# A change to a kernel

A Trainium2 kernel in raw Bass. Each change is traced through the code before it is run; then its result is given, and at the end why.

## The inputs

The reference program's inputs, by name, type and shape:

~~~text
L0_attn_a_x: float32 [16, 256, 256]
L0_attn_a_Wq: float32 [256, 256]
L0_attn_a_Wk: float32 [256, 256]
L0_attn_a_Wv: float32 [256, 256]
L0_attn_a_Wo: float32 [256, 256]
L0_attn_b_Wq: float32 [16, 256]
L0_attn_b_Wk: float32 [16, 256]
L0_attn_b_Wog: float32 [256, 256]
L0_attn_b_Wig: float32 [256, 256]
L0_attn_b_g_weight: float32 [256]
L0_ffn_gate_cp: float32 [2033]
L0_ffn_up_cp: float32 [2033]
L0_ffn_down_cp: float32 [2033]
~~~

## The kernel

This version passes the check below. Parts that the changes do not touch are left out, as marked.

~~~python
from contextlib import ExitStack
import numpy as np
import concourse.bass as bass
from concourse import mybir
ACT = mybir.ActivationFunctionType
ALU = mybir.AluOpType
AX = mybir.AxisListType
F32 = mybir.dt.float32
F32R = mybir.dt.float32r
BF16 = mybir.dt.bfloat16
P = 128
B = 16
S = 256
D = 256
# ... lines 15 to 18 left out
DK = D // H
# ... lines 20 to 23 left out
INTER = 1024
MT = INTER // P
# ... lines 26 to 30 left out
NF = 42
NFX = 3 * NF
# ... lines 33 to 47 left out
HALF = 64
K_S = 3 * DK
K_ST = K_S + 2
# ... lines 51 to 55 left out
def spline_features():
# ... lines 57 to 66 left out
    rows = np.arange(n) // D
    base = 127 * (rows // 64) + 2 * (rows % 64) - FRONT
# ... lines 69 to 113 left out
def build(nc, x, a_wq, a_wk, a_wv, a_wo, b_wq, b_wk, b_wog, b_wig, g_weight, cpw_in, psi_in, feat_in, mom_in,
          starts, out):
    outer = ExitStack()
    with outer:
# ... lines 118 to 145 left out
        cst = sb("cst", [NFX, 2, MT, P], F32R)
# ... lines 147 to 190 left out
        with ExitStack() as ft:
            stk = sb("stk", [P, 2, MT, 2 * S], F32R, ft)
# ... lines 193 to 203 left out
            gT_lo = sb("gT_lo", [P, 2, CT, S], F32R, ft)
            junk = sb("junk", [P, D], F32, ft)
            ssq = sb("ssq", [P, TB], F32, ft)
            vs = sb("vs", [P, TB], F32, ft)
            rr = sb("rr", [P, TB], F32, ft)
        row = iter(range(3 * MT))
        def gwork(n, parts=P):
            r = next(row)
            for _ in range(n - 1):
                next(row)
            return spline[0:parts, r:r + n, :]
        gx0, gx1, am, rms, gact_o = (gwork(2) for _ in range(5))
        gx = (gx0, gx1)
        qk = gwork(2, GR)
        am = am.rearrange("p t k -> p (t k)")[:, 0:AM]
        qs, ks, dec = (gwork(2, GR) for _ in range(3))
        kt, dt, fq, fk = (gwork(1, GR)[:, 0] for _ in range(4))
        wdx = nc.dram_tensor("wdx", [INTER + 1, D], F32, kind="Internal").ap()
        fx = nc.dram_tensor("fx", [2, 3 * FROWS + P, 2 * S], F32, kind="Internal").ap()
        s_x = [sem(f"x_loaded{n}") for n in range(4)]
        s_wqk, s_wv, s_w = sem("wq_wk_loaded"), sem("wv_loaded"), sem("other_weights_loaded")
        w_in = (a_wq, a_wk, a_wv, a_wo, b_wog, b_wig)
        w_sem = (s_wqk, s_wqk, s_wv, s_w, s_w, s_w)
        s_cp, s_feat, s_mom = sem("control_points_loaded"), sem("features_loaded"), sem("moment_table_loaded")
        s_zero, s_zeros = sem("zeros_made"), sem("zeros_stored")
        s_momh, s_moml = sem("moment_table_high"), sem("moment_table_low")
        s_c, s_ch = sem("factors_made"), sem("factors_high")
        s_ct, s_ce = sem("factors_turned"), sem("factors_stored")
        s_wdn, s_wdx, s_wd = sem("down_rows_made"), sem("down_rows_stored"), sem("down_rows_loaded")
        s_wdh, s_wdl = sem("down_high"), sem("down_low")
        s_ident = sem("ident_made")
        s_const = sem("constants_made")
        s_ones, s_stack = sem("first_stack_rows_set"), sem("stack_rows_set")
        s_prep_ps, s_prep_hi, s_prep_lo = sem("prep_turned"), sem("prep_high"), sem("prep_low")
        s_gc, s_gload = sem("gla_constants_made"), sem("gla_constants_loaded")
        per = {}
        def counted(name, n):
            s = sem(name)
            per[s.name] = n
            return s
        a_bn, a_mv, a_ve = counted("a_bn", 2), counted("a_mv", 2), counted("a_ve", 1)
        a_xn = counted("a_xn", 2)
        a_xl = counted("a_xl", 1)
        a_qkl = counted("a_qkl", 2)
        a_mx = counted("a_mx", NP)
        a_m = counted("a_m", 4)
        a_mh, a_ml = counted("a_mh", 2), counted("a_ml", 2)
        a_rd, a_at = counted("a_rd", 2), counted("a_at", 2)
        a_atl = counted("a_atl", 1)
        a_res = counted("a_res", 1)
        by_dve = [a_bn, a_mv, a_ve, a_xn, a_xl, a_qkl, a_mx, a_m, a_mh, a_ml, a_rd, a_at, a_atl, a_res]
        a_rs, a_pm = counted("a_rs", 1), counted("a_pm", NP)
        by_pool = [a_rs, a_pm]
        a_xh, a_qkh = counted("a_xh", 1), counted("a_qkh", 2)
        a_v, a_e = counted("a_v", 1), counted("a_e", NP)
        a_o, a_ath = counted("a_o", 2), counted("a_ath", 1)
        by_act = [a_xh, a_qkh, a_v, a_e, a_o, a_ath]
        a_xT, a_qkp, a_vp = counted("a_xT", 1), counted("a_qkp", 2), counted("a_vp", 1)
        a_sp, a_mT, a_stp = counted("a_sp", NP), counted("a_mT", 2), counted("a_stp", NP)
        a_pv, a_ot, a_atT, a_y = counted("a_pv", NP), counted("a_ot", 2), counted("a_atT", 1), counted("a_y", 1)
        by_pe = [a_xT, a_qkp, a_vp, a_sp, a_mT, a_stp, a_pv, a_ot, a_atT, a_y]
        N_STACK = 6
        a_stk = [counted(f"a_stk{h}", 16 * N_STACK) for h in range(2)]
        a_md = [counted(f"a_md{h}", 64) for h in range(2)]
        passed_dve, passed_pool = sem("passed_dve"), sem("passed_pool")
        passed_act, passed_sp = sem("passed_act"), sem("passed_sp")
        s_out = sem("out_stored")
        def ffn_semaphores():
            f = Signals()
            def own(n, count):
                return counted(f"f_{n}", count)
            f.bn, f.mv, f.nm, f.ve = own("bn", 4), own("mv", 4), own("nm", 1), own("ve", 1)
            f.xl, f.ml = own("xl", CT), own("ml", 1)
            f.up, f.il, f.res = own("up", MT), own("il", MT), own("res", 2)
            f.dve = [f.bn, f.mv, f.nm, f.ve, f.xl, f.ml, f.up, f.il, f.res]
            f.rs, f.mr = own("rs", 1), own("mr", 1)
            f.pool = [f.rs, f.mr]
            f.xn, f.xh, f.mh = own("xn", 4), own("xh", CT), own("mh", 1)
            f.si, f.ih = own("si", MT), own("ih", MT)
            f.act = [f.xn, f.xh, f.mh, f.si, f.ih]
# ... lines 284 to 291 stand in the diff
            f = Signals()
            def own(n, count=1):
                return counted(f"g_{n}", count)
            f.bn, f.mv, f.nm, f.ve, f.xl = own("bn", 2), own("mv", 2), own("nm"), own("ve"), own("xl")
            f.sf, f.rc, f.sb, f.qd, f.kd = own("sf"), own("rc", 2), own("sb"), own("qd"), own("kd")
            f.am, f.vs = own("am"), own("vs")
            f.dve = [f.bn, f.mv, f.nm, f.ve, f.xl, f.sf, f.rc, f.sb, f.qd, f.kd, f.am, f.vs]
            f.rs, f.mr = own("rs"), own("mr")
            f.rr, f.mu, f.res = own("rr"), own("mu", 2), own("res")
            f.pool = [f.rs, f.mr, f.rr, f.mu, f.res]
            f.xn, f.xh, f.gh, f.qs, f.kt, f.ks = own("xn", 2), own("xh"), own("gh"), own("qs"), own("kt"), own("ks")
            f.dt, f.de = own("dt"), own("de")
            f.wh, f.sq, f.rm, f.gs = own("wh"), own("sq", 2), own("rm", 2), own("gs")
            f.act = [f.xn, f.xh, f.gh, f.qs, f.kt, f.ks, f.dt, f.de, f.wh, f.sq, f.rm, f.gs]
            f.xT, f.qk, f.xw, f.ap, f.gi, f.o = own("xT"), own("qk"), own("xw"), own("ap"), own("gi"), own("o", 2)
            f.pe = [f.xT, f.qk, f.xw, f.ap, f.gi, f.o]
            return f
        g_ = gla_semaphores()
        def lead(eng, owned):
            for s in owned:
                eng.sem_inc(s, LEAD * per[s.name])
        def upto(s, b, k):
            return per[s.name] * (b + LEAD) + k
        def mm3(pe, dst, l_hi, l_lo, r_hi, r_lo, first, last):
            pe.matmul(dst, l_hi, r_hi, start=first, stop=False)
            pe.matmul(dst, l_hi, r_lo, start=False, stop=False)
            return pe.matmul(dst, l_lo, r_hi, start=False, stop=last)
        x_t = x.rearrange("b (t p) c -> p (b t) c", p=P)
        out_t = out.rearrange("b (t p) c -> p (b t) c", p=P)
        bank_y4 = bank_y[:, :].rearrange("p (t h w) -> p t h w", t=TB, h=HH)
        def run_periods(eng, period):
            period(0, 0, 0, prev=False)
            for b in range(1, B - 3):
                period(b, b // 2, b % 2)
            period(B - 3, B // 2 - 2, 1, nxt3=False)
            period(B - 2, B // 2 - 1, 0, nxt2=False, nxt3=False)
            period(B - 1, B // 2 - 1, 1, nxt=False, nxt2=False, nxt3=False)
        PAIRS = B // 2
        READY = (4, 7, 10)
        def group(n, after):
            return READY.index(n - after) if n - after in READY else None
        def run_pairs(period):
            def run(eng):
                period(0, 0, prev=False)
                with eng.Fori(0, PAIRS // 2 - 2) as j:
                    period(2 * j + 1, 1)
                    period(2 * j + 2, 0)
                period(PAIRS - 3, 1, nxt3=False)
                period(PAIRS - 2, 0, nxt2=False, nxt3=False)
                period(PAIRS - 1, 1, nxt=False, nxt2=False, nxt3=False)
            return run
        def run_gla(eng, period):
            period(0, 0, prev=False, prev2=False)
            period(1, 1, prev2=False)
            for n in range(2, B - 3):
                period(n, n % 2)
            period(B - 3, 1, nxt3=False)
            period(B - 2, 0, nxt3=False, nxt2=False)
            period(B - 1, 1, nxt3=False, nxt2=False, nxt=False)
            period(B, 0, nxt3=False, nxt2=False, nxt=False, cur=False)
        def rms_of(n):
            return rms if n < B - 1 else gx1
        def gate_of(n):
            return gact_o if n < B - 1 else gx0
        def load_weight(eng, n):
            eng.dma_start(wnat[:, n], w_in[n].rearrange("(o p) c -> p o c", p=P)).then_inc(w_sem[n], 16)
        def stack_rows(eng, u, h, r):
            for a in range(2):
                src = slice(HALF * a, HALF * a + HALF)
                rows = slice(HALF * a + DK * r, HALF * a + DK * r + DK)
                slots = slice(2 * r, 2 * r + 2) if r < 2 else slice(0, 4, 3)
                to, of = stack[rows, u, h].bitcast(F32), stage[src, h, slots, :].bitcast(F32)
                if r < 2:
                    to, of = to.rearrange("p i k s -> p i (k s)"), of.rearrange("p k s -> p (k s)")
                eng.dma_start(to, of).then_inc(a_stk[h], 16)
        def max_row(eng, u, h, a, n):
            row = HALF * a + K_S + n
            eng.dma_start(stack[row:row + 1, u, h, :, 0, :].bitcast(F32),
                          mrow[PR * a:PR * a + PR, h, n, :].bitcast(F32)).then_inc(a_md[h], 16)
        def out_bank(u, q):
            return ((bank_o, bank_y)[q][:, :], pair_b[:, q, :])[1 - u]
        block = outer.enter_context(nc.Block())
        @block.sync
        def _(sp):
            sp.dma_start(X[:, 0:TB, :], x_t[:, 0:TB, :]).then_inc(s_x[0], 16)
            load_weight(sp, 0)
            load_weight(sp, 2)
            sp.dma_start(X[:, TB:2 * TB, :], x_t[:, TB:2 * TB, :]).then_inc(s_x[1], 16)
            load_weight(sp, 3)
            sp.dma_start(X[:, 2 * TB:4 * TB, :], x_t[:, 2 * TB:4 * TB, :]).then_inc(s_x[2], 16)
            lead(sp, a_stk + a_md + f_.sp)
            def stack_half(b, u, h):
                sp.wait_ge(a_qkh, upto(a_qkh, b, h + 1))
                sp.sem_inc(passed_sp, 1)
                sp.wait_ge(a_qkl, upto(a_qkl, b, h + 1))
                sp.sem_inc(passed_sp, 1)
                sp.wait_ge(a_stp, upto(a_stp, b - 2, 4 * h + 4))
                for r in range(3):
                    stack_rows(sp, u, h, r)
            def max_rows(b, u, h):
                sp.wait_ge(a_ml, upto(a_ml, b, h + 1))
                for a in range(2):
                    for n in range(2):
                        max_row(sp, u, h, a, n)
            sp.wait_ge(s_ones, 1)
            sp.wait_ge(s_stack, 1)
            for b in range(2):
                if b:
                    sp.wait_ge(s_stack, 3)
                for h in range(2):
                    if b and h:
                        sp.wait_ge(a_ml, upto(a_ml, 0, 1))
                        for n in range(2):
                            max_row(sp, 0, 0, 0, n)
                    sp.wait_ge(a_qkh, upto(a_qkh, b, h + 1))
                    sp.wait_ge(a_qkl, upto(a_qkl, b, h + 1))
                    for r in range(2):
                        stack_rows(sp, b, h, r)
            sp.dma_start(cpw[:, :, :, :].rearrange("p w m k -> p (w m k)"), cpw_in).then_inc(s_cp, 16)
            sp.dma_start(flat[:, 14 * D:14 * D + MT * NF * WIN], psi_in).then_inc(s_cp, 16)
            sp.dma_start(mom[:, :, :], mom_in).then_inc(s_mom, 16)
            def store_down():
                sp.wait_ge(s_wdn, 5)
                sp.dma_start(wdx[0:INTER].rearrange("(n p) d -> p n d", p=P),
                             wdn[:, :, :, 0:D].rearrange("p q h d -> p (q h) d")).then_inc(s_wdx, 16)
                sp.dma_start(wdx[INTER:INTER + 1], wdn[0:1, 0, 0, 0:D]).then_inc(s_wdx, 16)
            def load_down(groups):
                sp.wait_ge(s_wdx, 32)
                for k in groups:
                    sp.dma_start(wd_lo[8 * k:8 * k + 8, :, :].bitcast(F32),
                                 wdx[64 * k + 1:64 * k + 65].rearrange("(m j) d -> j m d", j=8)).then_inc(s_wd, 16)
            def period(b, j, u, prev=True, nxt=True, nxt2=True, nxt3=True):
                if b < B - 4:
                    ahead = bass.ds(TB * (b + 4), TB)
                    sp.dma_start(X[:, ahead, :], x_t[:, ahead, :]).then_inc(s_x[3], 16)
                max_rows(b, u, 1)
                if nxt2:
                    stack_half(b + 2, u, 0)
                if nxt and not nxt2:
                    load_down(range(KG // 2))
                if nxt:
                    max_rows(b + 1, 1 - u, 0)
                if nxt2:
                    stack_half(b + 2, u, 1)
                if b in (1, 2):
                    sp.wait_ge(s_zero, 1)
                    sp.dma_start(copies[b - 1, :, D, :].rearrange("v (p k) -> v p k", k=32),
                                 zeros[48 * (b - 1):48 * b, :]).then_inc(s_zeros, 16)
                if b == 3:
                    sp.wait_ge(s_c, 24)
                    sp.dma_start(feat.rearrange("p r c -> p (r c)"), feat_in).then_inc(s_feat, 16)
                if b == 8:
                    store_down()
                if nxt and not nxt2:
                    f1_write_x(0, 0)
                    f1_write_moments(0, 0)
                    load_down(range(KG // 2, KG))
            copies = fx[:, 0:3 * FROWS, :].rearrange("u (v q) t -> u v q t", q=FROWS)
            def ffn(base, store, first):
                def write(u, slot, at, n, landed):
                    sp.dma_start(copies[u, 0:2, at:at + n, :].rearrange("v p t -> p v t"),
                                 fs[0:n, :, slot, :].bitcast(F32)).then_inc(landed, 16)
# ... lines 454 to 484 stand in the diff
                sp.dma_start(out_t[:, bass.ds(2 * TB * g, 2 * TB), :],
                             X[:, bass.ds(2 * TB * g, 2 * TB), :]).then_inc(s_out, 16)
            def load_gla_constants():
                sp.wait_ge(a_res, upto(a_res, B - 1, 1))
                sp.dma_start(gw_row[:, :], g_weight.rearrange("(o c) -> o c", o=1).to_broadcast([P, D])
                             ).then_inc(s_gload, 16)
                sp.dma_start(win[:, :, :], starts).then_inc(s_gload, 16)
            f1_write_x, f1_write_moments, f1_read, run_f1 = ffn(0, lambda g: None, load_gla_constants)
            f2_write_x, f2_write_moments, f2_read, run_f2 = ffn(PAIRS, store, lambda: None)
            run_periods(sp, period)
# ... lines 495 to 510 stand in the diff
                sp.wait_ge(f_.res, upto(f_.res, 2 * PAIRS - 1, h + 1))
                tok = slice(TB * (B - 2 + h), TB * (B - 1 + h))
                sp.dma_start(out_t[:, tok, :], X[:, tok, :]).then_inc(s_out, 16)
            sp.wait_ge(s_out, 16 * (PAIRS + 1))
        @block.gpsimd
        def _(pool):
            pool.memset(ident[:, :], 0.0).then_inc(s_ident, 1)
            pool.wait_ge(s_ident, 1)
            pool.affine_select(out=ident[:, :], in_=ident[:, :], compare_op=ALU.not_equal, fill=1.0, base=0,
                               pattern=[[-1, P]], channel_multiplier=1).then_inc(s_ident, 1)
            pool.wait_ge(s_ident, 2)
            pool.tensor_copy(ident16[:, :], ident[:, :]).then_inc(s_ident, 1)
            pool.memset(half_neg[:, :], -0.5).then_inc(s_const, 1)
            lead(pool, by_pool + f_.pool + g_.pool)
            def ones_rows(u, a):
                rows = slice(HALF * a + 2 * DK, HALF * a + HALF)
                pool.memset(stack[rows, u, :, :, 1].bitcast(F32), 1.0).then_inc(s_stack, 1)
                pool.wait_ge(s_stack, 2 * u + a)
            def rstd(b, u):
                pool.wait_ge(a_ve, upto(a_ve, b, 1))
                pool.tensor_tensor(rs[:, u, :], ve[:, u, :], half_neg[:, 0:TB], ALU.pow).then_inc(a_rs, 1)
            def mask(b, p):
                pool.wait_ge(a_e, upto(a_e, b, p + 1))
                pool.sem_inc(passed_pool, 1)
                diag = prob[:, p % 4, :, 0:2 * P].rearrange("p h (t q) -> p h t q", t=2)
                pool.affine_select(out=diag, in_=diag, compare_op=ALU.is_ge, fill=0.0, base=0,
                                   pattern=[[0, 2], [0, 2], [1, P]], channel_multiplier=-1).then_inc(a_pm, 1)
            def factor_piece(n):
                w, k = divmod(n, 8)
                if n == 0:
                    pool.wait_ge(s_cp, 32)
                    pool.wait_ge(s_prep_ps, 7)
                else:
                    pool.wait_ge(s_c, n)
                if k < 4:
                    m = slice(2 * k, 2 * k + 2)
                    pool.tensor_tensor(prod[:, m], psi[:, m], cpw[:, w, m].rearrange("p m (o k) -> p m o k", o=1)
                                       .to_broadcast([P, 2, NF, WIN]), ALU.mult).then_inc(s_c, 1)
                elif k < 6:
                    m = slice(4 * (k - 4), 4 * (k - 4) + 4)
                    pool.tensor_tensor(prod[:, m, :, 0:3], prod[:, m, :, 0:3], prod[:, m, :, 3:6],
                                       ALU.add).then_inc(s_c, 1)
                elif k == 6:
                    pool.tensor_tensor(prod[:, :, :, 0], prod[:, :, :, 0], prod[:, :, :, 1], ALU.add).then_inc(s_c, 1)
                else:
                    dst = cx[:, w, :, 0].bitcast(F32) if w < 2 else cd[:, :, :]
                    pool.tensor_tensor(dst, prod[:, :, :, 0], prod[:, :, :, 2], ALU.add).then_inc(s_c, 1)
            def low_factors(w):
                pool.wait_ge(s_ch, w + 1)
                pool.tensor_tensor(cx[:, w, :, 2], cx[:, w, :, 0].bitcast(F32), cx[:, w, :, 1].bitcast(F32),
                                   ALU.subtract).then_inc(s_c, 1)
            pool.wait_ge(s_const, 1)
            ones_rows(0, 1)
            rstd(0, 0)
            pool.memset(quarter[:, :], 0.25).then_inc(s_const, 1)
            pool.memset(V[:, :, :, :, DK:DK + 1], 1.0).then_inc(s_const, 1)
            pool.memset(V[:, :, :, :, DK + 1:32], 0.0).then_inc(s_const, 1)
            rstd(1, 1)
            pool.memset(causal_neg[:, :, :, :], 0.0).then_inc(s_const, 1)
            pool.wait_ge(s_const, 5)
            for n in range(2):
                i = pool.affine_select(out=causal_neg[:, n], in_=causal_neg[:, n], compare_op=ALU.is_ge,
                                       fill=NEG, base=HALF * n, pattern=[[-HALF, 2], [1, P]],
                                       channel_multiplier=-1)
            i.then_inc(s_const, 1)
            pool.wait_ge(s_const, 6)
            ones_rows(1, 0)
            ones_rows(1, 1)
            rstd(2, 0)
            pool.memset(zeros[:, :], 0.0).then_inc(s_zero, 1)
            def period(b, j, u, prev=True, nxt=True, nxt2=True, nxt3=True):
                for p in range(NP):
                    mask(b, p)
                    if 4 <= NP * b + p < 28:
                        factor_piece(NP * b + p - 4)
                    if NP * b + p in (28, 29):
                        low_factors(p - 4)
                    if p == 4 and nxt3:
                        rstd(b + 3, 1 - u)
                    if p == 4 and nxt2 and not nxt3:
# ... lines 591 to 620 left out
            def g_residual(n):
# ... lines 622 to 626 left out
                pool.sem_inc(passed_pool, 1)
# ... lines 628 to 662 left out
        def _(pe):
# ... lines 664 to 706 left out
            def scores(b, u, p, both=False):
# ... lines 708 to 712 left out
                for t, at_col in ((1, 0), (0, S)):
                    for n in range(2):
                        rows = slice(HALF * n, HALF * n + K_S)
                        pe.matmul(dst[:, n, at_col:at_col + S], stack[rows, u, h, p % PR, 0, P * t:P * t + P],
                                  stack[rows, u, h, p % PR, 1, :], start=(t == 1), stop=False,
                                  tile_position=(HALF * n, 0))
                return dst
            def hide_future(dst):
                for half in range(2):
                    for n in range(2):
                        rows = slice(HALF * n, HALF * n + HALF)
                        blocks = dst[:, n, P:3 * P].rearrange("p (b k) -> p b k", b=2)
                        keys = ident16[rows, rows].rearrange("p (o k) -> p o k", o=1).to_broadcast([HALF, 2, HALF])
                        i = pe.matmul(blocks[:, :, HALF * half:HALF * half + HALF], causal_neg[rows, n, half, :],
                                      keys, start=False, stop=half == 1, tile_position=(HALF * n, 0))
# ... lines 728 to 733 left out
            def shifted(b, u, p):
# ... lines 735 to 738 left out
                for t, at_col in ((1, 0), (0, S)):
                    for n in range(2):
                        rows = slice(HALF * n, HALF * n + K_ST)
                        i = pe.matmul(pair_a[:, n, at_col:at_col + S], stack[rows, u, h, p % PR, 1, P * t:P * t + P],
                                      stack[rows, u, h, p % PR, 0, :], start=True, stop=True,
# ... lines 744 to 782 left out
            def turn_factors(n):
                w, half = divmod(n, 2)
                pe.wait_ge(s_c, 25 + w)
                for k in range(4):
                    i = pe.transpose(factor_bank[n % 2][0:NFX, P * k:P * k + P],
                                     cx[:, w, 4 * half + k].rearrange("p c f -> p (c f)").bitcast(F32), ident[:, :])
                i.then_inc(s_ct, 1)
            def turn_down(half):
                for k in range(4):
                    i = pe.transpose(factor_bank[half][0:NF, P * k:P * k + P], cd[:, 4 * half + k, :], ident[:, :])
                i.then_inc(s_ct, 1)
            def down_rows(n):
                half, c = divmod(n, 2)
# ... lines 796 to 798 left out
                for k in range(4):
                    i = pe.matmul(factor_bank[n % 2][:, P * k:P * k + P], feat[:, 4 * half + k, P * c:P * c + P],
                                  cdT[:, 4 * half + k, :], start=True, stop=True)
# ... lines 802 to 880 left out
                        f1_turn(0, 0, bank_t)
                    if p == 2 and prev:
                        pe.wait_ge(a_at, upto(a_at, b - 1, 1))
                        turn_o(b - 1, 1)
                    if p == 3:
                        if nxt2:
                            pe.wait_ge(a_xl, upto(a_xl, b + 2, 1))
                            pe.wait_ge(a_res, upto(a_res, b - 2, 1))
                            pe.wait_ge(a_qkl, upto(a_qkl, b + 1, 2))
                            proj_qk(b + 2, u, 0)
                        if nxt and not nxt2:
                            pe.wait_ge(a_res, upto(a_res, b - 2, 1))
                            pe.wait_ge(a_qkl, upto(a_qkl, b + 1, 2))
                            f1_turn(0, 1, bank_p)
                            pe.wait_ge(f_.xl, upto(f_.xl, 0, 1))
                        if prev:
                            pe.wait_ge(a_ml, upto(a_ml, b, 2))
                            turn_att(b - 1)
                    if p == 4 and nxt:
                        pe.wait_ge(a_at, upto(a_at, b - 1, 2))
                        proj_v(b + 1, 1 - u)
                    if p == 5:
                        if nxt2:
                            pe.wait_ge(a_qkl, upto(a_qkl, b + 2, 1))
                            proj_qk(b + 2, u, 1)
                        if nxt and not nxt2:
                            f1_moments(0, bank_p)
                        if nxt:
                            pe.wait_ge(a_ml, upto(a_ml, b, 2))
                            pe.wait_ge(a_atl, upto(a_atl, b - 1, 1))
                            turn_max(b + 1, 0)
                    if p == 6:
                        if nxt:
                            pe.wait_ge(a_v, upto(a_v, b + 1, 1))
                        else:
                            pe.wait_ge(a_at, upto(a_at, b - 1, 2))
                        turn_o(b, 0)
                    if p == 7 and prev:
                        if nxt2:
                            pe.wait_ge(a_qkl, upto(a_qkl, b + 2, 2))
                        elif nxt:
                            pe.wait_ge(f_.ml, upto(f_.ml, 0, 1))
                        pe.wait_ge(a_res, upto(a_res, b - 2, 1))
                        proj_out(b - 1)
                    if not nxt:
                        if p == 0:
                            pe.wait_ge(a_mx, upto(a_mx, B - 1, NP))
                        if p in (1, 5):
                            if p == 5:
                                pe.wait_ge(f_.ml, upto(f_.ml, 1, 1))
                            for c in range(CT):
                                f1_turn(1 + p // 4, c, pair_b[:, c, :])
                        if p == 3:
                            f1_moments(1, pair_b[:, 0, :])
            run_attention = period
            def ffn(base, ahead, tail, first):
                def turn_in(g, c, dst):
                    pe.wait_ge(f_.xn, upto(f_.xn, base + g, 4))
                    for t in range(2 * TB):
                        i = pe.transpose(dst[:, P * t:P * t + P], xr[:, t, P * c:P * c + P],
                                         ident[:, :])
                    i.then_inc(f_.xT, 1)
                def moments(g, dst):
                    pe.wait_ge(s_moml, 1)
                    pe.wait_ge(f_.xl, upto(f_.xl, base + g, CT))
                    for c in range(CT):
                        i = mm3(pe, dst[:, :], mom_hi[:, c, :], mom_lo[:, c, :], fs[:, 0, c, :], fs[:, 1, c, :],
                                c == 0, c == CT - 1)
                    i.then_inc(f_.mp, 1)
                def down(g, m):
                    pe.wait_ge(f_.il, upto(f_.il, base + g, m + 1))
                    for t in range(2 * TB):
                        if m == 0 and t % TB == 0:
                            pe.wait_ge(f_.res, upto(f_.res, base + g - 1, 1 + t // TB))
                        tok = slice(P * t, P * t + P)
                        dst = (bank_o, bank_y)[t // TB][:, D * (t % TB):D * (t % TB) + D]
                        i = mm3(pe, dst, in_hi[:, m % LAG, tok], in_lo[:, m % LAG, tok], wd_hi[:, m, :], wd_lo[:, m, :],
                                m == 0 and t % TB == 0, m == MT - 1 and t % TB == TB - 1)
                        if m == MT - 1 and t == TB - 1:
                            i.then_inc(f_.dp, 1)
# ... lines 961 to 968 stand in the diff
                        pe.wait_ge(f_.up, upto(f_.up, base + g, m - 1))
                        pe.matmul(pair_b[:, m % 2, :], cst[:, 1, m, :], stk[0:NFX, u, m, :], start=True,
                                  stop=True).then_inc(f_.upp, 1)
                        if not prev:
                            first(m)
                        if m == BEHIND and nxt2:
                            moments(g + 2, bank_t)
                        if m == MT - 1 and nxt3:
                            pe.wait_ge(f_.ml, upto(f_.ml, base + g + 2, 1))
                            turn_in(g + 3, 0, bank_t)
                            turn_in(g + 3, 1, bank_p)
                        if m >= BEHIND or prev:
                            down(g if m >= BEHIND else g - 1, (m - BEHIND) % MT)
                        if nxt and not nxt2:
                            ahead(m)
                        if not nxt:
                            tail(m)
                def run():
                    run_pairs(period)(pe)
                    for m in range(MT - BEHIND, MT):
                        down(PAIRS - 1, m)
                return turn_in, moments, run
            def g_turn(n, u, dst=bank_t):
                pe.wait_ge(g_.xn, upto(g_.xn, n, 2))
                pe.wait_ge(g_.xl, upto(g_.xl, n - 1, 1))
                for c in range(CT):
                    for t in range(TB):
                        i = pe.transpose(dst[:, S * c + P * t:S * c + P * t + P], gx[u][:, t, P * c:P * c + P],
                                         ident[:, :])
                i.then_inc(g_.xT, 1)
            def g_project(n, u):
                pe.wait_ge(g_.xl, upto(g_.xl, n, 1))
                pe.wait_ge(g_.qs, upto(g_.qs, n - 1, 1))
                pe.wait_ge(g_.kt, upto(g_.kt, n - 1, 1))
                for w in range(2):
                    for c in range(CT):
                        i = mm3(pe, bank_p[0:GR, S * w:S * w + S], wqk_hi[:, w, c, :], wqk_lo[:, w, c, :],
                                gT_hi[:, u, c, :], gT_lo[:, u, c, :], c == 0, c == CT - 1)
                i.then_inc(g_.qk, 1)
            def g_products(n):
                pe.wait_ge(g_.kd, upto(g_.kd, n, 1))
                pe.wait_ge(g_.qd, upto(g_.qd, n, 1))
                pe.wait_ge(g_.am, upto(g_.am, n - 1, 1))
                for at, rows, k, q in ((0, GR, 0, 0), (P, CROSS, 0, 1), (2 * P, GR, 1, 1)):
                    k, q = slice(P * k, P * k + P), slice(P * q, P * q + P)
                    i = pe.matmul(pair_a[:, 0, at:at + P], qk[0:rows, 1, k], qk[0:rows, 0, q], start=True, stop=True)
                i.then_inc(g_.ap, 1)
            def g_values(n, u):
                pe.wait_ge(g_.xl, upto(g_.xl, n, 1))
                pe.wait_ge(g_.wh, upto(g_.wh, n - 1, 1))
                for t in range(TB):
                    for c in range(CT):
                        tok = slice(P * t, P * t + P)
                        i = mm3(pe, pair_a[:, 1, D * t:D * t + D], gT_hi[:, u, c, tok], gT_lo[:, u, c, tok],
                                wog[0][:, c, :], wog[1][:, c, :], c == 0, c == CT - 1)
                i.then_inc(g_.xw, 1)
            def g_gate_in(n, u):
                pe.wait_ge(g_.rm, upto(g_.rm, n - 2, 2))
                pe.wait_ge(g_.gs, upto(g_.gs, n - 2, 1))
                for q in range(TB):
                    tok = slice(P * q, P * q + P)
                    for c in range(CT):
                        i = mm3(pe, out_bank(u, q)[:, D:2 * D], gT_hi[:, u, c, tok], gT_lo[:, u, c, tok],
                                wig[0][:, c, :], wig[1][:, c, :], c == 0, False)
                i.then_inc(g_.gi, 1)
            def g_output(n, u):
                pe.wait_ge(g_.gh, upto(g_.gh, n, 1))
                pe.wait_ge(g_.wh, upto(g_.wh, n, 1))
                pe.wait_ge(g_.am, upto(g_.am, n, 1))
                for q in range(TB):
                    for part in range(2):
                        cols = slice(D * part, D * part + D)
                        for t in range(q + 1):
                            tok = slice(P * (q + t), P * (q + t) + P)
                            i = pe.matmul(out_bank(u, q)[:, cols], am[:, tok], val[:, u, t, cols], start=False,
                                          stop=part == 1 and t == q)
                    i.then_inc(g_.o, 1)
            def gla():
                g_values(0, 0)
                def period(n, u, prev2=True, prev=True, cur=True, nxt=True, nxt2=True, nxt3=True):
# ... lines 1049 to 1114 left out
        def _(act):
# ... lines 1116 to 1168 left out
            def store_factors(n):
                w, half = divmod(n, 2)
                act.wait_ge(s_ct, n + 1)
                act.activation(cst[:, w, 4 * half:4 * half + 4, :],
                               factor_bank[n % 2][0:NFX, :].rearrange("p (m k) -> p m k", m=4), ACT.Copy).then_inc(s_ce, 1)
            def store_down(half):
                act.wait_ge(s_ct, 5 + half)
                act.activation(cdT[:, 4 * half:4 * half + 4, :],
                               factor_bank[half][0:NF, :].rearrange("p (m k) -> p m k", m=4),
                               ACT.Copy).then_inc(s_ce, 1)
            def spread_rows(n):
                half, c = divmod(n, 2)
                blocks = slice(4 * half, 4 * half + 4)
# ... lines 1182 to 1191 left out
            def high_down(n):
                act.wait_ge(s_wd, 256)
                rows = slice(2 * n, 2 * n + 2)
                act.activation(wd_hi[:, rows, :], wd_lo[:, rows, :].bitcast(F32), ACT.Copy).then_inc(s_wdh, 1)
# ... lines 1196 to 1275 left out
            def ffn(base, ahead, tail, first):
                def normalise4(g, tiles=range(2 * TB)):
                    act.wait_ge(f_.mr, upto(f_.mr, base + g, 1))
                    act.wait_ge(f_.xT, upto(f_.xT, base + g - 1, CT))
                    act.sem_inc(passed_act, 1)
# ... lines 1281 to 1283 left out
                def high_x(g, c, src):
                    act.wait_ge(f_.xT, upto(f_.xT, base + g, c + 1))
                    act.wait_ge(f_.xw, upto(f_.xw, base + g - 1, 64))
                    act.activation(fs[:, 0, c, :], src[:, :], ACT.Copy).then_inc(f_.xh, 1)
                def high_moments(g, src):
                    act.wait_ge(f_.mp, upto(f_.mp, base + g, 1))
                    act.wait_ge(f_.mw, upto(f_.mw, base + g - 1, 32))
# ... lines 1291 to 1333 left out
            def g_norm(n, u):
# ... lines 1335 to 1337 left out
                act.sem_inc(passed_act, 1)
# ... lines 1339 to 1354 left out
            def g_decays(n, u):
                act.wait_ge(g_.dt, upto(g_.dt, n, 1))
                for rows, cut in (((0, 32), P), ((32, CROSS), 0), ((NEAR[0], GR), 64)):
                    to, of = dec[rows[0]:rows[1], u], dt[rows[0]:rows[1]]
# ... lines 1359 to 1362 left out
            def g_high_values(n, u):
                act.wait_ge(g_.xw, upto(g_.xw, n, 1))
# ... lines 1365 to 1451 left out
        def _(dve):
            dve.memset(stack[2 * DK:HALF, 0, :, :, 1].bitcast(F32), 1.0).then_inc(s_ones, 1)
            lead(dve, by_dve + f_.dve + g_.dve)
            def stats(b, u):
# ... lines 1456 to 1458 left out
                dve.sem_inc(passed_dve, 1)
# ... lines 1460 to 1630 left out
            def low_down(n):
                dve.wait_ge(s_wdh, n + 1)
                rows = slice(2 * n, 2 * n + 2)
                dve.tensor_tensor(wd_lo[:, rows, :], wd_lo[:, rows, :].bitcast(F32), wd_hi[:, rows, :].bitcast(F32),
                                  ALU.subtract).then_inc(s_wdl, 1)
            def ffn(base, ahead, tail, first):
# ... lines 1637 to 1639 left out
                def mean_rest(g):
                    dve.wait_ge(f_.bn, upto(f_.bn, base + g, 4))
                    dve.sem_inc(passed_dve, 1)
# ... lines 1643 to 1660 left out
                def gated(g, m):
                    dve.wait_ge(f_.upp, upto(f_.upp, base + g, m + 1))
# ... lines 1663 to 1705 left out
            def g_stats(n, u):
# ... lines 1707 to 1709 left out
                dve.sem_inc(passed_dve, 1)
# ... lines 1711 to 1819 left out
def kernel(**inputs):
# ... lines 1821 to 1832 left out
    rows = np.stack([spline_rows(m) % INTER for m in range(MT)], axis=1)
    first = 127 * (rows // 64) + 2 * (rows % 64)
# ... lines 1835 to 1844 left out
~~~

## The check

Each version is built for the chip and then run in the instruction-level simulator with its race detector on. The run must end, and the outputs must be finite and agree with the reference within bounds. A version can fail by a data race, a semaphore race, a deadlock, NaN or inf, wrong values, a read of memory that it has not written, or a refusal by the build. The simulator fills memory that was never written with NaN and refuses most reads of bytes that still belong to an earlier tile.

## Change 1, to the kernel above

~~~diff
--- before.py
+++ after.py
@@ -284,8 +284,9 @@
             f.xT, f.mp = own("xT", CT), own("mp", 1)
             f.gp, f.upp, f.dp = own("gp", MT), own("upp", MT), own("dp", MT + 1)
             f.pe = [f.xT, f.mp, f.gp, f.upp, f.dp]
-            f.xw, f.mw, f.ld = own("xw", 64), own("mw", 32), own("ld", 16 * MT)
-            f.sp = [f.xw, f.mw, f.ld]
+            f.xw, f.mw = own("xw", 64), own("mw", 32)
+            f.ld = [own(f"ld{half}", 8 * MT) for half in range(2)]
+            f.sp = [f.xw, f.mw] + f.ld
             return f
         f_ = ffn_semaphores()
         def gla_semaphores():
@@ -454,31 +455,35 @@
                     sp.dma_start(copies[u, 2, at:at + n, :], fs[0:n, 0, slot, :].bitcast(F32)).then_inc(landed, 16)
                 def write_x(g, u):
                     sp.wait_ge(f_.xl, upto(f_.xl, base + g, CT))
-                    sp.wait_ge(f_.ld, upto(f_.ld, base + g - 2, 16 * MT))
+                    for half in range(2):
+                        sp.sem_inc(passed_sp, 1)
+                        sp.wait_ge(f_.ld[half], upto(f_.ld[half], base + g - 2, 8 * MT))
                     for c in range(CT):
                         write(u, c, P * c, P, f_.xw)
                 def write_moments(g, u):
                     sp.wait_ge(f_.ml, upto(f_.ml, base + g, 1))
                     write(u, CT, 2 + 2 * FSTEP, P - 2, f_.mw)
-                def read(g, u):
+                def read(g, u, half):
                     sp.wait_ge(f_.xw, upto(f_.xw, base + g, 64))
                     sp.wait_ge(f_.mw, upto(f_.mw, base + g, 32))
-                    sp.wait_ge(f_.upp, upto(f_.upp, base + g - 1, 1))
-                    for m in range(MT):
+                    sp.sem_inc(passed_sp, 1)
+                    sp.wait_ge(f_.upp, upto(f_.upp, base + g - 2, MT // 2 * (half + 1)))
+                    for m in range(MT // 2 * half, MT // 2 * (half + 1)):
                         at = 2 + KG * m
                         rows = fx[u, at:at + 9 * FSTEP, :].rearrange("(r q) t -> r q t", q=FSTEP)[:, 0:NB, :]
-                        sp.dma_start(stk[0:NFX, u, m, :].bitcast(F32), rows).then_inc(f_.ld, 16)
+                        sp.dma_start(stk[0:NFX, u, m, :].bitcast(F32), rows).then_inc(f_.ld[half], 16)
                 def period(g, u, prev=True, nxt=True, nxt2=True, nxt3=True):
                     if nxt2 and prev:
                         write_x(g + 2, u)
-                    if nxt:
-                        read(g + 1, 1 - u)
+                    if nxt and prev:
+                        read(g + 1, 1 - u, 1)
                     if prev:
                         store(g - 1)
                     else:
                         first()
                     if nxt2:
                         write_moments(g + 2, u)
+                        read(g + 2, u, 0)
                 return write_x, write_moments, read, run_pairs(period)
             def store(g):
                 sp.wait_ge(f_.res, upto(f_.res, g + PAIRS, 2))
@@ -495,16 +500,22 @@
             f1_write_x(1, 1)
             sp.wait_ge(s_zeros, 32)
             sp.wait_ge(a_stp, upto(a_stp, B - 2, NP))
-            f1_read(0, 0)
+            for half in range(2):
+                f1_read(0, 0, half)
             f1_write_moments(1, 1)
             f1_write_x(2, 0)
             sp.wait_ge(a_stp, upto(a_stp, B - 1, NP))
+            for half in range(2):
+                f1_read(1, 1, half)
             run_f1(sp)
             f2_write_x(0, 0)
             f2_write_moments(0, 0)
-            f2_read(0, 0)
+            for half in range(2):
+                f2_read(0, 0, half)
             f2_write_x(1, 1)
             f2_write_moments(1, 1)
+            for half in range(2):
+                f2_read(1, 1, half)
             f2_write_x(2, 0)
             run_f2(sp)
             for h in range(2):
@@ -961,8 +972,9 @@
                     i.then_inc(f_.dp, 1)
                 def period(g, u, prev=True, nxt=True, nxt2=True, nxt3=True):
                     for m in range(MT):
-                        if m == 0:
-                            pe.wait_ge(f_.ld, upto(f_.ld, base + g, 16 * MT))
+                        if m % (MT // 2) == 0:
+                            landed = f_.ld[m // (MT // 2)]
+                            pe.wait_ge(landed, upto(landed, base + g, 8 * MT))
                         pe.wait_ge(f_.si, upto(f_.si, base + g, m - 1))
                         pe.matmul(pair_a[:, m % 2, :], cst[:, 0, m, :], stk[0:NFX, u, m, :], start=True,
                                   stop=True).then_inc(f_.gp, 1)
~~~

### Trace

1. The diff, hunk by hunk.
- `ffn_semaphores`: the single `f.ld` (16·MT = 128 per group) becomes `f.ld[0]` and `f.ld[1]`, 8·MT = 64 per group each; `f.sp` lists both.
- `write_x`: two waits, one for each half of group g−2, each preceded by `sem_inc(passed_sp, 1)`. This guards `fx[u]`.
- `read(g, u, half)`: four loads into `stk[0:NFX, u, m, :]`. The wait changes from `upp` of g−1, count 1, to `upp` of g−2, count 4 or 8.
- `period` on SP: reads half 1 of g+1 if `prev`, and half 0 of g+2 at the end.
- Prologues of both FFN runs: groups 0 and 1 are read in full.
- PE `period`: waits at m = 0 on `ld[0]` and at m = 4 on `ld[1]`.

2. Counts. With MT = 1024/128 = 8, a half is four DMAs of 16, so 64, which is 8·MT. `own("ld0", 64)` registers `per` by name, and `lead(sp, a_stk + a_md + f_.sp)` still receives a flat list. The counts agree. One extra semaphore is added; the total cannot be counted from the printed lines.

3. Which loads happen. The f1 prologue reads groups 0 and 1 whole. Period 0: `prev` is false, so no half 1; `write_moments(2, 0)`, then `read(2, 0, 0)`. Period 1: `write_x(3, 1)`, `read(2, 0, 1)`, `write_moments(3, 1)`, `read(3, 1, 0)`. Period 6 (`nxt2=False`): `read(7, 1, 1)`. Period 7: none. Every half of groups 0 to 7 is loaded exactly once, and f2 is alike. That closes.

4. Is `stk` overwritten while PE reads it? `read(2, 0, 0)` overwrites blocks 0..3 of slot 0 after `upp` of group 0 reaches 4. `upp` m is incremented by the matmul on `stk[0:NFX, u, m, :]`, and the `gp` matmul of the same m precedes it. The Trainium skill's TensorE page states that matmuls complete in program order, so four `upp` increments cover both readers of blocks 0..3. Half 1 waits for 8 and covers 4..7. The slot is safe.

5. Is `fx` safe? `write_x(3, 1)` needs group 1's loads from `fx[1]` finished, and waits on both halves of group 1. `write_moments(3, 1)` follows it in program order. `read(g)` waits on `xw` 64 and `mw` 32 of its group. The regions are right provided those waits mean what they say; step 8 tests that.

6. The earlier f1 load of group 1. It follows the printed wait on `a_stp` for B−1, so PE's shifted matmuls are done. Whether `stk` lies over `stack` or something else is in lines left out. The new threshold is 8·(LEAD−1) + 4 or 8, at most 8·LEAD, already supplied by PE's lead if its left-out lead line matches the others. `fx[1]` was written by `f1_write_x(1, 1)` and `f1_write_moments(1, 1)` before it. Nothing printed fails here.

7. Can the new waits form a cycle? `read(g+2, u, 0)` at the end of SP period g needs `upp` 4 of group g. PE's m = 0..3 need only `ld[0]` of g, issued in SP period g−2 or the prologue. PE's m = 4 needs `ld[1]` of g, issued in SP period g−1 or the prologue, before the wait in question. `ml` of g+2 comes from `moments(g + 2, bank_t)` inside period g. At the seam, `f2_read(1, 1, half)` waits on `upp` of f1's group 7 and precedes `f2_write_x(2, 0)`; in the printed steady code `turn_in(g + 3, ...)` also comes after the `upp` of m = 7. No cycle appears in the printed lines.

8. Can the increments of two groups on one half-semaphore be outstanding together? Take `ld[0]` in f1, counting above the lead.
- Prologue: group 0 brings 64. `f1_write_x(2, 0)` waits for both halves of group 0, so group 1's loads start after group 0 has landed. Group 1 is to take the count to 128.
- SP period 0: `read(2, 0, 0)` adds four more DMAs, taking it towards 192. Before it stand `xw` and `mw` of group 2 and `upp` 4 of group 0. The `upp` wait proves that `ld[0]` of group 0 landed, not of group 1.
- PE first waits for `ld[0]` of group 1 (128) at m = 0 of period 1, after all of period 0. Nothing in SP period 0 waits on `ld` of group 1.

So no wait on `ld[0]` puts the increments of group 2's half-0 loads after those of group 1's. As far as waits on `ld[0]` show, PE's wait for 128 can then be met by, say, 48 from group 1 and 16 from group 2.

9. Does queue order close that? All loads are issued by `sp.dma_start`. The DMA page of the Trainium skill says completion is not FIFO per issuing engine, and warns that two in-flight DMAs sharing a semaphore can satisfy a wait before the earlier one has fully landed. `stk` slots 0 and 1 are different memory, so no data dependence orders the loads either. Other printed semaphores follow this distinction: `s_x[0]`, `s_x[1]` and `s_x[2]` are separate for loads on the same queue. The suspicion stands.

10. The old line for comparison: `upto(f_.upp, base + g - 1, 1)` required the first `upp` of g−1, which lies behind PE's wait for all 128 of `ld` of g−1. Each group's loads were thus known landed before the next group's increments could begin. Moving to g−2 keeps the slot protection and drops this one.

11. The same in the steady loop. At SP period g, `write_x(g + 2, u)` waits on `ld[0]` of g while `ld[0]` of g+1 was issued at the end of period g−1; the SP wait is ambiguous too, unless another wait has proved g landed. For g = 1, `ld[0]` of group 2 is issued in period 0 and SP's wait for group 1 comes afterwards. That also weakens step 5, which leans on the same ambiguous wait.

12. `ld[1]`: `read(g + 1, 1 - u, 1)` follows `write_x(g + 2, u)`, which waits on `ld[1]` of g, so the half is ordered in most periods. In period 6 there is no `write_x`, and the `upp` wait for group 5 says nothing about `ld[1]` of group 6; the gap opens there also. `sem_inc(passed_sp, 1)` waits for nothing and orders no load.

13. Weighing. Counts, slot reuse, loop coverage and progress close on printed lines. The fault met first is at `read(2, 0, 0)` in SP period 0: its increments of `ld[0]` are unordered with PE's wait for group 1 and with SP's own wait in `write_x(3, 1)`. Stale `stk` data or an `fx` race would only follow if such a wait passed before the loads it counts had landed. The missing order holds on every schedule, so the forecast is a semaphore race; the remaining doubt is how strictly the detector treats loads from one queue.

Verdict before the run: it fails with a semaphore race (chance of passing: 23 in 100).

### Result

The version failed with a semaphore race.

~~~text
SemaphoreRace: PE (I-15053) waits for semaphore $196 f_ld0 >= 256, which can be met by SP (I-657) (incremented it to 208), SP (I-658) (incremented it to 224), SP (I-659) (incremented it to 240), SP (I-660) (incremented it to 256) and also by SP (I-679) (incremented it to 272), SP (I-680) (incremented it to 288), SP (I-681) (incremented it to 304), SP (I-682) (incremented it to 320): on hardware the wait may pass after either.
~~~

## Trying a fix

Step 8 found this. `f_ld0 >= 256` is PE's group 1 wait, I-657 to I-660 are group 1's loads, and I-679 to I-682 are group 2's. `read` must see its half's previous group landed; one wait there covers both halves, both runs and `write_x`.

~~~diff
--- before.py
+++ after.py
@@ -469,4 +469,6 @@
                     sp.sem_inc(passed_sp, 1)
                     sp.wait_ge(f_.upp, upto(f_.upp, base + g - 2, MT // 2 * (half + 1)))
+                    sp.sem_inc(passed_sp, 1)
+                    sp.wait_ge(f_.ld[half], upto(f_.ld[half], base + g - 1, 8 * MT))
                     for m in range(MT // 2 * half, MT // 2 * (half + 1)):
                         at = 2 + KG * m
~~~

Each group's increments on a half-semaphore now follow all those of the group before, so neither PE's waits nor those in `write_x` are ambiguous. For group 0 the lead meets the wait; later it names loads already issued, so no cycle arises. The early two-group reads stay. The remaining risk is a hidden data race at group 1's earlier load into `stk`, whose placement is left out, though the wait on `a_stp` suggests it is guarded. Chance of passing: 86 in 100.

The patched version passed the check.

The run confirms that one wait in `read` clears the reported race and that no second fault hid behind it; the patched version was not run on a chip. The patch cures the fault and keeps the early reads. With it the same half of two successive groups cannot be in flight together, although their `stk` slots differ. Separate semaphores for each slot and half would also serve.

## Why change 1 failed

The deciding rule is in the DMA page of the Trainium skill: completion is not FIFO per issuing engine, and two in-flight DMAs sharing a semaphore can pass a wait early. Before the change, the wait on `upp` of group g−1 stood behind PE's wait for all of that group's loads. Whether a chip could read stale `stk` data was not run.

The trace in hindsight. Step 8 decided it, with step 9 supplying the rule. The result settles step 13's doubt about how strictly same-queue loads are treated. Steps 11 and 12 named further gaps, SP's wait in `write_x` and `ld[1]` in period 6; the message does not report them, and the patched version has neither, since `read` waits for the previous group's same half. The trace did not name as a gap the f2 prologue, where `f2_read(0, 0, half)` and `f2_read(1, 1, half)` also share semaphores without a wait for group 0 between them; the same new wait closes it. Step 6 leaned on left-out lines for PE's lead and for whatever `stk` lies over.

To carry over. When a wait before a DMA is loosened to let loads run a group further ahead, check besides buffer reuse whether it also proved that the previous loads on the same semaphore had landed. If it did, one cure is to issue more on that semaphore behind some order, direct or through another semaphore, that for each wait counting the previous loads comes after that wait or after another wait for those loads. If two groups are to be in flight without such an order and a wait has to tell one from the other, give each its own semaphore.
